# A change to a kernel

A Trainium2 kernel in Tile for eight cores. Each change is traced through the code before it is run; then its result is given, and at the end why.

## The inputs

From the reference program:

~~~python
kernel_name = 'mk_adaln_d1_jaxref_r4_e1c3d7'
~~~

The reference program's inputs, by name, type and shape, before any split over the cores:

~~~text
L0_attn_X: bfloat16 [4, 1024, 512]
L0_attn_Wq: bfloat16 [512, 512]
L0_attn_bq: bfloat16 [512]
L0_attn_Wk: bfloat16 [512, 512]
L0_attn_bk: bfloat16 [512]
L0_attn_Wv: bfloat16 [512, 512]
L0_attn_bv: bfloat16 [512]
L0_attn_Wo: bfloat16 [512, 512]
L0_attn_bo: bfloat16 [512]
L0_ffn_gate_w: bfloat16 [512, 64]
L0_ffn_bias: bfloat16 [64]
L0_ffn_w_gate: bfloat16 [64, 512, 192]
L0_ffn_w_up: bfloat16 [64, 512, 192]
L0_ffn_w_down: bfloat16 [64, 192, 512]
L0_ffn_ws_gate: bfloat16 [512, 192]
L0_ffn_ws_up: bfloat16 [512, 192]
L0_ffn_ws_down: bfloat16 [192, 512]
L0_c: bfloat16 [4, 512]
L0_wmod: bfloat16 [512, 3072]
~~~

## The kernel

This version passes the check below. Parts that the changes do not touch are left out, as marked.

~~~python
import numpy as np
import ml_dtypes
from concourse import mybir, bass
F32 = mybir.dt.float32
BF = mybir.dt.bfloat16
F16 = mybir.dt.float16
I32 = mybir.dt.int32
U32 = mybir.dt.uint32
ACT = mybir.ActivationFunctionType
OP = mybir.AluOpType
AX = mybir.AxisListType
GRP = [list(range(8))]
ALL8 = ("core_a", "core_b", "hbm")
def input_shard_spec():
    return {
        "L0_attn_X": (("core_a", "core_b"), None, None),
        "L0_attn_Wq": ("hbm", None),
        "L0_attn_Wk": ("hbm", None),
        "L0_attn_Wv": ("hbm", None),
        "L0_attn_bq": ("hbm",),
        "L0_attn_bk": ("hbm",),
        "L0_attn_bv": ("hbm",),
# ... lines 23 to 27 left out
from concourse.libnrt import CoreAddress, get_dma_mask_from_physical, logical_to_physical_core_id
def exchange(tc, out, in_, rearrange=None, repeat=None):
    with tc.collective(replica_groups=GRP, shared_outs=[out], sems=1) as cc:
        (recv,) = cc.sems
        n = cc.remote_dma_broadcast_einops(out, in_, remote_sem=recv, rearrange=rearrange, repeat=repeat)
        cc.wait_inc(recv, n, acquire=[out])
def kernel(tc, ins, outs):
# ... lines 35 to 41 left out
    def const(pool, name, arr, dt, eng=None):
        npdt = {F32: np.float32, BF: bfnp, F16: np.float16}[dt]
        t = nc.inline_tensor(np.ascontiguousarray(arr.astype(npdt)), name="c_" + name)
        s = pool.tile(list(arr.shape), dt, name=name)
        (eng or nc.sync).dma_start(s[:], t[:])
        return s
    import contextlib
    import itertools
    with contextlib.ExitStack() as st:
        keep = st.enter_context(tc.sbuf_pool(name="keep", bufs=1))
        ps = st.enter_context(tc.psum_pool(name="ps", bufs=2))
        dram = st.enter_context(tc.tile_pool(name="dram", bufs=1, space=bass.MemoryType.DRAM))
        def psm():
            return ps.tile([128, 512], F32, name="sm", bufs=3)
        modb = keep.tile([128, 4, 2048], F32, name="modb")
        x_all = keep.tile([128, 8, 512], BF, name="x_all")
        WoT = keep.tile([128, 4, 512], BF, name="WoT")
        o_all = [keep.tile([128, 8, 128], F16, name=f"o_all{h}") for h in range(2)]
        s1 = contextlib.ExitStack()
        p1 = s1.enter_context(tc.sbuf_pool(name="ph1", bufs=1))
        s0 = contextlib.ExitStack()
        p0 = s0.enter_context(tc.sbuf_pool(name="ph0", bufs=1, side="right"))
        w2 = s0.enter_context(tc.sbuf_pool(name="w2", bufs=2, side="right"))
        mh = keep.tile([128, 8], F32, name="mh")
        nc.vector.memset(mh[:], -0.5)
        wz = p0.tile([128, 512], BF, name="wz")
        nc.vector.memset(wz[:], 0.0)
        dmy2 = p0.tile([128, 8], F32, name="dmy2")
        nc.scalar.activation(dmy2[:], mh[:], ACT.Exp)
        c_sb = p0.tile([4, 512], BF, name="c_sb")
        nc.sync.dma_start(c_sb[:], g["c"][:, :])
        qi = np.arange(128)
        NEG = -1e30
        cst = np.concatenate([np.eye(128), np.where(qi[None, :] > qi[:, None], NEG, 0.0), np.where(qi[:, None] > qi[None, :], NEG, 0.0)], axis=1)
        cb3 = const(keep, "cb3", cst, BF)
        ib, mS, mT = cb3[:, 0:128], cb3[:, 128:256], cb3[:, 256:384]
        x_sb = p0.tile([128, 8, 512], BF, name="x_sb")
        xr = g["X"][0].rearrange("(t p) d -> p t d", p=128)
        nc.sync.dma_start(x_sb[:, 0:2], xr[:, 0:2])
        wm = p0.tile([128, 4, 384], BF, name="wm")
# ... lines 82 to 85 left out
        for nm in ("Wk", "Wq", "Wv"):
            w_sb[nm] = p0.tile([128, 2, 512], BF, name=nm + "s")
            nc.sync.dma_start(w_sb[nm][:], g[nm][:, :].rearrange("(o p) d -> p o d", p=128))
        bqk = p0.tile([128, 2, 2], BF, name="bqk")
# ... lines 90 to 92 left out
        if_ = keep.tile([128, 128], F32, name="if_")
        ih = keep.tile([128, 128], F16, name="ih")
        nc.gpsimd.tensor_copy(if_[:], ib)
        nc.gpsimd.tensor_copy(ih[:], ib)
        dmy = p0.tile([128, 8], F32, name="dmy")
        nc.gpsimd.memset(dmy[:], 1.0)
        nc.gpsimd.tensor_tensor(dmy[:], dmy[:], mh[:], OP.pow)
        warm = ps.tile([128, 512], F32, name="tr", bufs=1)
# ... lines 101 to 104 left out
        pt = ps.tile([128, 4, 4], BF, name="sm", bufs=3)
        for i in range(4):
            nc.tensor.transpose(pt[:, i, :], c_sb[:, i * 128:i * 128 + 128], ib[0:4, 0:4])
        cT = p0.tile([128, 16], F32, name="cT")
        nc.vector.tensor_copy(cT[:], pt[:].rearrange("p k b -> p (k b)"))
        e0 = p0.tile([128, 16], F32, name="e0")
# ... lines 111 to 114 left out
        sT = p0.tile([128, 2, 16], BF, name="sT")
# ... lines 116 to 122 left out
        mod_mine = p0.tile([128, 12], F32, name="mod_mine")
        nc.vector.tensor_copy(mod_mine[:], pm[:, 0:12])
        modT = p0.tile([128, 8, 12], F32, name="modT")
        exchange(tc, modT[:], mod_mine[:], repeat="R p f -> S p R f")
        mv = modT[:].rearrange("p r f -> p (r f)").rearrange("p (c b) -> p c b", b=4)
        sc1 = p0.tile([128, 8, 5], F32, name="sc1")
        nc.vector.memset(sc1[:], 0.0)
        nc.vector.tensor_copy(sc1[:, :, 0:4], mv[:, 0:8, :])
        scb = p0.tile([128, 8, 1], F32, name="scb")
        nc.vector.tensor_copy(scb[:], sc1[:, :, bass.ds(my_b, 1)])
        nc.vector.tensor_scalar(scb[:, 4:8, :], scb[:, 4:8, :], 1.0, None, op0=OP.add)
        sah = p0.tile([128, 4, 2], BF, name="sah")
        nc.vector.tensor_copy(sah[:, :, 0:1], scb[:, 0:4, :])
        nc.vector.tensor_tensor(sah[:, :, 1:2], scb[:, 0:4, :], sah[:, :, 0:1], OP.subtract)
        mf = keep.tile([128, 4, 4, 4], F32, name="mf")
        t0 = p0.tile([128, 4, 4], F32, name="t0")
# ... lines 139 to 146 left out
        pf = ps.tile([128, 512], F32, name="tr", bufs=1)
        nc.tensor.transpose(pf[0:64, 0:128], mf[:].rearrange("p s b k -> p (s b k)"), if_[:])
        mfT = p0.tile([64, 128], F32, name="mfT")
        nc.vector.tensor_copy(mfT[:], pf[0:64, 0:128])
        moddram = dram.tile([4, 4, 512], F32, name="moddram")
# ... lines 152 to 160 left out
        for nm in ("Wk", "Wq", "Wv"):
            wt = p0.tile([128, 4, 256], BF, name=nm + "T")
            pt = ps.tile([128, 4, 256], BF, name="sm", bufs=3)
# ... lines 164 to 168 left out
        st6 = p0.tile([128, 8, 6], F32, name="st6")
        mvr = p0.tile([128, 8, 2], F32, name="mvr")
        rstd = p0.tile([128, 8], F32, name="rstd")
        nmr = p0.tile([128, 8], F32, name="nmr")
        hhi = [p0.tile([128, 4, 512], F16, name=f"hhi{n}") for n in range(2)]
        hlo = [p0.tile([128, 4, 512], F16, name=f"hlo{n}") for n in range(2)]
        xn = [p0.tile([128, 512], F32, name="xn", bufs=8) for t in range(8)]
        for n in range(2):
# ... lines 177 to 188 left out
            for k in range(4):
                if k % 2 == 0:
                    ptw = ps.tile([128, 2, 512], F32, name="big", bufs=2)
                pt = ptw[:, k % 2, :]
                for t in range(4):
                    nc.tensor.transpose(pt[:, t * 128:t * 128 + 128], xn[4 * n + t][:, k * 128:k * 128 + 128], if_[:])
                nc.scalar.activation(hhi[n][:, k, :], pt, ACT.Identity, scale=scb[:, 4 + k, :])
                nc.vector.scalar_tensor_tensor(hlo[n][:, k, :], pt, scb[:, 4 + k, :], hhi[n][:, k, :], OP.mult, OP.subtract)
        sc = float(32.0 ** -0.25)
        pb = psm()
        for qk, nm in ((0, "Wq"), (1, "Wk")):
            for o in range(2):
                for k in range(4):
                    nc.tensor.matmul(pb[:, (qk * 2 + o) * 2:(qk * 2 + o) * 2 + 2], wT[nm][:, k, o * 128:o * 128 + 128], sah[:, k, :], start=k == 0, stop=k == 3, skip_group_check=True)
        bqs = p0.tile([128, 2, 2], F32, name="bqs")
        nc.vector.tensor_reduce(bqs[:].rearrange("p a b -> p (a b)"), pb[:, 0:8].rearrange("p (a b) -> p a b", b=2), axis=AX.X, op=OP.add)
        nc.vector.tensor_tensor(bqs[:], bqs[:], bqk[:], OP.add)
        nc.vector.tensor_scalar(bqs[:], bqs[:], sc, None, op0=OP.mult)
        sar = p0.tile([128, 4, 2, 128], BF, name="sar")
        for k in range(4):
            nc.gpsimd.tensor_copy(sar[:, k], sah[:, k, :].unsqueeze(2).to_broadcast([128, 2, 128]))
        o_mine = [p1.tile([128, 8, 128], F16, name=f"o_mine{h}") for h in range(2)]
        QS = [p1.tile([128, 4, 1024], F16, name=f"QS{o}") for o in range(2)]
        KS = [p1.tile([128, 4, 1024], F16, name=f"KS{o}") for o in range(2)]
        qn = [p1.tile([128, 1024], F16, name=f"qn{o}") for o in range(2)]
        kn = [p1.tile([128, 1024], F16, name=f"kn{o}") for o in range(2)]
        V = p1.tile([128, 8, 8, 33], F16, name="V")
        ql = [p0.tile([128, 1024], F16, name=f"ql{i}") for i in range(4)]
        one_d = nc.inline_tensor(np.concatenate([np.ones((1, 4096), np.float16), np.zeros((63, 4096), np.float16)]), name="c_one")
        def proj(o, qk, n):
            nm, nat = (("Wq", qn), ("Wk", kn))[qk]
            pq = psm()
            for i in range(8):
                src = hhi[n] if i < 4 else hlo[n]
                nc.tensor.matmul(pq[:], wT[nm][:, i % 4, o * 128:o * 128 + 128], src[:, i % 4, :], start=i == 0, stop=i == 7)
            sl_ = slice(n * 512, n * 512 + 512)
            nc.scalar.activation(nat[o][:, sl_], pq[:], ACT.Identity, scale=sc, bias=bqs[:, qk, o:o + 1])
            q32 = w2.tile([128, 512], F32, name="q32")
            nc.scalar.activation(q32[:], pq[:], ACT.Identity, scale=sc, bias=bqs[:, qk, o:o + 1])
            nc.gpsimd.tensor_tensor(ql[o * 2 + qk][:, sl_], q32[:], nat[o][:, sl_], OP.subtract)
        def stack(o, qk):
            S, nat = ((QS, qn), (KS, kn))[qk]
            lo = ql[o * 2 + qk]
            dh = dram.tile([128, 1024], F16, name=f"dh{o}{qk}")
            dl = dram.tile([128, 1024], F16, name=f"dl{o}{qk}")
            nc.sync.dma_start(dh[:], nat[o][:])
            nc.sync.dma_start(dl[:], lo[:])
            for j, src in enumerate((dh, dl, dh) if qk == 0 else (dh, dh, dl)):
                nc.sync.dma_start(S[o][j * 32:j * 32 + 32, :, :], src[:].rearrange("(h p) f -> p h f", h=4))
# ... lines 238 to 240 left out
        patx = contextlib.ExitStack()
        pa_ = patx.enter_context(tc.sbuf_pool(name="pat", bufs=2))
        CHB = [[(0, 512, 512)], [(1, 512, 512)], [(2, 512, 512)], [(3, 512, 512)], [(4, 512, 512)], [(5, 640, 384), (7, 896, 128)]]
        CHA = [[(0, 0, 512)], [(1, 128, 384), (3, 384, 128)], [(2, 256, 256), (6, 768, 256)]]
        def row_max(p, order):
            o, pr = p // 2, p % 2
            for qh in order:
                full = o in stacked
                mx = pa_.tile([128, 2, 4, 2], F32, name=f"mxt{qh}")
                for i in range(4 * qh, 4 * qh + 4):
                    W = 128 * (i + 1)
                    for c0 in range(0, W, 512):
                        w = min(512, W - c0)
                        pp = ps.tile([128, 2, 512], F32, name="big", bufs=2)
# ... lines 255 to 261 left out
                        if c0 + w == W:
                            for h in range(2):
                                nc.tensor.matmul(pp[:, h, w - 128:w], ib, mS, start=False, stop=True, skip_group_check=True)
                        nc.vector.tensor_reduce(mx[:, :, i % 4, c0 // 512], pp[:, :, 0:w], axis=AX.X, op=OP.max)
                        yield 0.07 + 2 * w / 960, mx[0:1, 0, i % 4, c0 // 512:c0 // 512 + 1]
                mneg = pa_.tile([128, 8], F32, name="mneg")
                if qh == 0:
                    nc.vector.tensor_scalar(mneg[:], mx[:].rearrange("p h i c -> p (h i) c")[:, :, 0], -1.0, None, op0=OP.mult)
                else:
                    nc.vector.tensor_reduce(mneg[:], mx[:].rearrange("p h i c -> p (h i) c"), axis=AX.X, op=OP.max, negate=True)
                pp = ps.tile([8, 128], F32, name="tr", bufs=1)
                nc.tensor.transpose(pp[0:8, 0:128], mneg[:], if_[:])
                mr = pa_.tile([8, 128], F16, name="mr")
                nc.scalar.copy(mr[:], pp[0:8, 0:128])
                for h in range(2):
                    nc.scalar.dma_start(QS[o][96:97, 2 * pr + h, qh * 512:qh * 512 + 512], mr[4 * h:4 * h + 4, :])
        stacked = set()
        def soft(p):
            o, pr = p // 2, p % 2
            PTs = [pa_.tile([128, 9, 512], F16, name="PT", bufs=3) for _ in range(2)]
            loc = {}
            def chunk(hh, gi, grp):
                hd = 2 * pr + hh
                pp = psm()
                c0 = 0
                for j, q0, w in grp:
                    nc.tensor.matmul(pp[:, c0:c0 + w], KS[o][:, hd, j * 128:j * 128 + 128], QS[o][:, hd, q0:q0 + w],
                                     start=c0 == 0, stop=True, skip_group_check=True)
                    if q0 == j * 128:
                        nc.tensor.matmul(pp[:, c0:c0 + 128], ib, mT, start=False, stop=True, skip_group_check=True)
                    for q in range(q0, q0 + w, 128):
                        loc[(j, q // 128)] = (gi, c0 + q - q0)
                    c0 += w
                nc.scalar.activation(PTs[hh][:, gi, :], pp[:], ACT.Exp)
            for hh in range(2):
                for gi, grp in enumerate(CHB):
                    chunk(hh, gi, grp)
                    yield 0.3
            for hh in range(2):
                for gi, grp in enumerate(CHA):
                    chunk(hh, 6 + gi, grp)
                    yield 0.3
            for hh in range(2):
                po = psm()
                for i in range(8):
                    for j in range(i + 1):
                        gi, c0 = loc[(j, i)]
                        nc.tensor.matmul(po[:, i * 33:i * 33 + 33], PTs[hh][:, gi, c0:c0 + 128], V[:, j, p * 2 + hh, :], start=j == 0, stop=j == i, skip_group_check=True)
                    if i % 2:
                        yield (0.1, 0.2, 0.35, 0.45)[i // 2]
                ou = pa_.tile([128, 8, 33], F32, name="ou")
                nc.scalar.copy(ou[:].rearrange("p i d -> p (i d)"), po[:, 0:264])
                rc = pa_.tile([128, 8, 1], F32, name="rc")
                nc.vector.reciprocal(rc[:], ou[:, :, 32:33])
                c0 = pr * 64 + hh * 32
                nc.gpsimd.tensor_tensor(o_mine[o][:, :, c0:c0 + 32], ou[:, :, 0:32], rc[:].to_broadcast([128, 8, 32]), OP.mult)
        loads = []
        def gated(src):
            if loads:
                dst, el, dr = loads.pop(0)
                nc.gpsimd.tensor_copy(el, src)
                nc.gpsimd.dma_start(dst, dr)
        steps = [0]
        def weave(main, fill, alpha):
            budget = 0.0
            for d, src in main:
                steps[0] += 1
                if steps[0] > 26:
                    gated(src)
                budget += d * alpha
                while budget > 0.0:
                    c = next(fill, None)
                    if c is None:
                        return
                    budget -= c
        def vproj():
# ... lines 338 to 340 left out
            bv2 = p0.tile([128, 256], F32, name="bv2")
            nc.vector.tensor_tensor(bv2[:], pbv[:, 0:256], bv_b[:], OP.add)
            yield 1.0
            for t in range(8):
                pv = psm()
                for i in range(8):
                    src = hhi[t // 4] if i < 4 else hlo[t // 4]
                    nc.tensor.matmul(pv[:, 0:256], src[:, i % 4, (t % 4) * 128:(t % 4) * 128 + 128], wT["Wv"][:, i % 4, :], start=i == 0, stop=i == 7)
                v32 = w2.tile([128, 256], F32, name="v32")
                nc.scalar.copy(v32[:], pv[:, 0:256])
                nc.gpsimd.tensor_tensor(V[:, t, :, 0:32], v32[:].rearrange("p (h d) -> p h d", h=8),
                                        bv2[:].rearrange("p (h d) -> p h d", h=8), OP.add)
                yield 0.53
        def fill0():
            proj(0, 1, 1)
            yield 0.1
            proj(0, 0, 1)
            yield 3.6
            stack(0, 1)
            stack(0, 0)
            stacked.add(0)
            yield from vproj()
            for n in range(2):
                for qk in (1, 0):
                    proj(1, qk, n)
                    yield 2.1
            stack(1, 1)
            stack(1, 0)
            stacked.add(1)
        def maxes():
            for p in range(4):
                yield from row_max(p, (0, 1) if p == 0 else (1, 0))
        for o in range(2):
            nc.sync.dma_start(KS[o][96:128, :, :], one_d[0:32, :])
            nc.sync.dma_start(QS[o][96:128, :, :], one_d[32:64, :])
        bv_b = p0.tile([128, 256], BF, name="bv_b")
        nc.sync.dma_start(bv_b[:], g["bv"][:].unsqueeze(0).to_broadcast([128, 256]))
        main = maxes()
        weave(main, fill0(), 0.8)
        s0.close()
        pw = st.enter_context(tc.sbuf_pool(name="pw", bufs=1, side="right"))
        wg = pw.tile([128, 8, 4, 192], BF, name="wg")
        wu = pw.tile([128, 8, 4, 192], BF, name="wu")
        wd = pw.tile([96, 8, 2, 512], BF, name="wd")
        sg = pw.tile([128, 4, 192], BF, name="sg")
        su = pw.tile([128, 4, 192], BF, name="su")
        sd = pw.tile([96, 2, 512], BF, name="sd")
        for j in range(1, 4):
            loads.append((modb[:, :, j * 512:j * 512 + 512], modb[0:1, 0, j * 512:j * 512 + 1], moddram[j:j + 1, :, :].to_broadcast([128, 4, 512])))
        for t, nm in ((wg, "w_gate"), (wu, "w_up")):
            for e in range(8):
                loads.append((t[:, e], t[0:1, e, 0, 0:1], g[nm][e, :, :].rearrange("(p k) f -> p k f", p=128)))
# ... lines 393 to 402 left out
        dm_e = pad((ae_e[:, None] == np.tile(ar(8), 8)[None, :]) * 1.0)
        dm_a = pad((ae_a[:, None] == np.repeat(ar(12), 8)[None, :]) * 1.0)
        cf = const(pw, "cf", np.concatenate([np.tile(rst.reshape(1, 256), (128, 1)),
                                             np.tile(kbase.reshape(1, 64), (128, 1)), dm_e, dm_a], axis=1), F32)
        rsts, kbs, dme, dma_ = cf[:, 0:256], cf[:, 256:320], cf[0:96, 320:384], cf[0:96, 384:480]
        cbt = const(pw, "cbt", np.concatenate([np.where(qi[:, None] < qi[None, :], 0.0, -1.0), np.ones((128, 128))], axis=1), BF)
        tri, ones = cbt[:, 0:128], cbt[:, 128:256]
        rowid = np.repeat(ar(32)[None, :] * 128 + qi[:, None] - 2048.0, 8, axis=1)
        eind = pad((ae_e[:, None] == ar(8)[None, :]) * 1.0)
        ch = const(pw, "ch", np.concatenate([rowid, eind], axis=1), F16)
        rowc, eindc = ch[:, 0:256], ch[0:96, 256:264]
        gw = keep.tile([128, 4, 64], BF, name="gw")
        bo_b = keep.tile([128, 512], BF, name="bo_b")
        eb_b = keep.tile([128, 64], BF, name="eb_b")
        pat2 = patx.enter_context(tc.sbuf_pool(name="pat2", bufs=1))
        wo_sb = pat2.tile([128, 4, 512], BF, name="wo_sb")
        nc.sync.dma_start(wo_sb[:], g["Wo"][:, :].rearrange("(o p) d -> p o d", p=128))
        nc.sync.dma_start(gw[:], g["gate_w"][:, :].rearrange("(k p) n -> p k n", p=128))
        gwf = keep.tile([128, 4, 64], F32, name="gwf")
        nc.gpsimd.tensor_copy(gwf[:], gw[:])
        ones32 = pat2.tile([128, 128], F32, name="ones32")
        nc.gpsimd.memset(ones32[:], 1.0)
        gp = pat2.tile([128, 4, 4, 64], F32, name="gp")
        gs = pat2.tile([128, 512], F32, name="gs")
        Gh = pw.tile([128, 4, 4, 64], F16, name="Gh")
        Gl = pw.tile([128, 4, 4, 64], F16, name="Gl")
        lgc = pw.tile([128, 2, 4, 64], F32, name="lgc")
        for i, sec in ((1, 1), (0, 2)):
            for b in range(4):
                nc.gpsimd.tensor_tensor(gp[:, :, b], gwf[:], mf[:, sec, b, :].unsqueeze(2).to_broadcast([128, 4, 64]), OP.mult)
            gt = pat2.tile([128, 2, 256], F32, name="gt")
            gk = gp[:].rearrange("p k b e -> p k (b e)")
            nc.gpsimd.tensor_tensor(gt[:], gk[:, 0:2], gk[:, 2:4], OP.add)
            nc.gpsimd.tensor_tensor(gs[:, i * 256:i * 256 + 256], gt[:, 0], gt[:, 1], OP.add)
        nc.gpsimd.tensor_copy(Gh[:], gp[:])
        nc.gpsimd.tensor_tensor(Gl[:], gp[:], Gh[:], OP.subtract)
        def prep_router():
            pc = ps.tile([128, 512], F32, name="tr", bufs=1)
            nc.tensor.matmul(pc[:], ones32[:], gs[:], start=True, stop=True)
            nc.vector.tensor_copy(lgc[:].rearrange("p i b e -> p (i b e)"), pc[:])
            yield 1.0
        def zipped(main, side, skip, every):
            for i, v in enumerate(main):
                yield v
                if i >= skip and i % every == 0:
                    w = next(side, None)
                    if w is not None:
                        yield w
            yield from side
        nc.sync.dma_start(bo_b[:], g["bo"][:].unsqueeze(0).to_broadcast([128, 512]))
        nc.sync.dma_start(eb_b[:], g["bias"][:].unsqueeze(0).to_broadcast([128, 64]))
        xg = pw.tile([128, 4, 512], F32, name="xg")
        pas = []
        def half_wo():
            for b in range(4):
                if b % 2 == 0:
                    pas.append(ps.tile([128, 2, 512], F32, name="big", bufs=2))
                pt = ps.tile([128, 2, 128], F16, name="sm", bufs=3)
                for k in range(2):
                    nc.tensor.transpose(pt[:, k, :], o_all[0][:, 2 * b + k, :], ih[:])
                oT = pw.tile([128, 2, 128], F16, name=f"oTa{b}")
                nc.vector.tensor_copy(oT[:], pt[:])
                for k in range(2):
                    nc.tensor.matmul(pas[b // 2][:, b % 2, :], oT[:, k, :], WoT[:, 2 * k, :], start=k == 0, stop=False, skip_group_check=True)
                yield 1.0
        def prep_wot():
            for kk in range(2):
                pt = ps.tile([128, 2, 512], BF, name="sm", bufs=3)
                for k in range(2):
                    for o in range(4):
                        nc.tensor.transpose(pt[:, k, o * 128:o * 128 + 128], wo_sb[:, o, (kk * 2 + k) * 128:(kk * 2 + k) * 128 + 128], ib)
                nc.scalar.copy(WoT[:, kk * 2:kk * 2 + 2, :], pt[:])
                yield 0.6
        def fill1():
            yield from soft(0)
            yield from soft(1)
            exchange(tc, o_all[0][:], o_mine[0][:], rearrange="R p S f -> S p R f")
            yield from prep_wot()
            for b in range(4):
                nc.gpsimd.tensor_tensor(xg[:, b, :], bo_b[:], modb[:, b, 0:512], OP.mult)
                nc.gpsimd.tensor_tensor(xg[:, b, :], xg[:, b, :], x_all[:, 2 * b, :], OP.add)
            yield from soft(2)
            yield from zipped(soft(3), itertools.chain(half_wo(), prep_router()), 2, 2)
        fill = fill1()
        weave(main, fill, 0.8)
        while loads:
            dst, el, dr = loads.pop(0)
            nc.gpsimd.dma_start(dst, dr)
        for _ in fill:
            pass
        exchange(tc, o_all[1][:], o_mine[1][:], rearrange="R p S f -> S p R f")
        patx.close()
        s1.close()
        p2 = st.enter_context(tc.sbuf_pool(name="ph2", bufs=1, reuse_waits="tile"))
        v2 = st.enter_context(tc.sbuf_pool(name="v2", bufs=2, reuse_waits="tile"))
        Gts = [p2.tile([128, 6, 512], BF, name=f"Gt{i}") for i in range(3)]
        dmy3 = p2.tile([128, 8], F32, name="dmy3")
        nc.scalar.activation(dmy3[:], mh[:], ACT.Sigmoid)
        x1 = xg
        h2T = p2.tile([128, 4, 4, 128], F16, name="h2T")
        sum1 = p2.tile([128, 4], F32, name="sum1")
        ssq = p2.tile([128, 4], F32, name="ssq")
        nmn = p2.tile([128, 4], F32, name="nmn")
        rs2 = p2.tile([128, 4], F32, name="rs2")
        nm2 = p2.tile([128, 4], F32, name="nm2")
        h2d = dram.tile([4, 8, 128, 512], F16, name="h2d")
        cum = p2.tile([128, 256], F32, name="cum")
        lgp = ps.tile([128, 256], F32, name="tr", bufs=1)
        A = {}
        lgf = sb_ = p2.tile([128, 4, 64], F32, name="sb_")
        bas = tmp = p2.tile([128, 4, 64], F32, name="tmp")
        def s1(b):
            pt = ps.tile([128, 2, 128], F16, name="sm", bufs=3)
            for k in range(2):
                nc.tensor.transpose(pt[:, k, :], o_all[1][:, 2 * b + k, :], ih[:])
            A["oT", b] = oT = v2.tile([128, 2, 128], F16, name="oT")
            (nc.vector.tensor_copy if b % 2 else nc.scalar.copy)(oT[:], pt[:])
        def sM(b):
            A["pa", b] = pa = pas[b // 2][:, b % 2, :]
            for k in range(2):
                nc.tensor.matmul(pa, A["oT", b][:, k, :], WoT[:, 2 * k + 1, :], start=False, stop=k == 1, skip_group_check=True)
        def sA(b):
            A["xn", b] = t1 = v2.tile([128, 512], F32, name="x2n", bufs=4)
            nc.vector.tensor_tensor(t1[:], A["pa", b], modb[:, b, 0:512], OP.mult)
            c = slice(b, b + 1)
            nc.vector.scalar_tensor_tensor(x1[:, b, :], t1[:], 1.0, xg[:, b, :], OP.mult, OP.add, accum_out=sum1[:, c])
            nc.vector.tensor_scalar(nmn[:, c], sum1[:, c], -1.0 / 512.0, None, op0=OP.mult)
            nc.scalar.activation(t1[:], x1[:, b, :], ACT.Square, bias=nmn[:, c], accum_out=ssq[:, c])
        def sB(b):
            c = slice(b, b + 1)
            nc.vector.tensor_scalar(rs2[:, c], ssq[:, c], 1.0 / 512.0, 1e-5, op0=OP.mult, op1=OP.add)
            nc.gpsimd.tensor_tensor(rs2[:, c], rs2[:, c], mh[:, c], OP.pow)
            nc.gpsimd.tensor_tensor(nm2[:, c], nmn[:, c], rs2[:, c], OP.mult)
        def sT(b):
            A["pt", b] = pt = ps.tile([128, 512], F32, name="sm", bufs=3)
            for k in range(4):
                nc.tensor.transpose(pt[:, k * 128:k * 128 + 128], x1[:, b, k * 128:k * 128 + 128], if_[:])
            A["hi", b] = hi = v2.tile([128, 512], F16, name="xb", bufs=4)
            nc.scalar.copy(hi[:], pt[:])
        def sL(b):
            A["lo", b] = lo = v2.tile([128, 512], F16, name="xb", bufs=4)
            nc.vector.tensor_tensor(lo[:], A["pt", b][:], A["hi", b][:], OP.subtract)
        def sG(b, part):
            for k in range(4):
                w = A[part, b][:, k * 128:k * 128 + 128]
                for q, G in enumerate((Gh, Gl) if part == "hi" else (Gh,)):
                    nc.tensor.matmul(lgp[:, b * 64:b * 64 + 64], w, G[:, k, b, :], start=part == "hi" and k == 0 and q == 0, stop=part == "lo" and k == 3, skip_group_check=True)
        def sX(b):
            nc.scalar.activation(A["xn", b][:], x1[:, b, :], ACT.Identity, scale=rs2[:, b:b + 1], bias=nm2[:, b:b + 1])
        def sF(b):
            nc.vector.scalar_tensor_tensor(bas[:, b, :], lgc[:, 0, b, :], nm2[:, b:b + 1], lgc[:, 1, b, :], OP.mult, OP.add)
            nc.vector.scalar_tensor_tensor(lgf[:, b, :], lgp[:, b * 64:b * 64 + 64], rs2[:, b:b + 1], bas[:, b, :], OP.mult, OP.add)
        def sm(b):
            hm = A["xn", b]
            nc.gpsimd.tensor_tensor(hm[:], hm[:], modb[:, b, 1024:1536], OP.mult)
        def sh(b):
            A["h2", b] = h2 = v2.tile([128, 512], F16, name="h2", bufs=4)
            nc.gpsimd.tensor_tensor(h2[:], A["xn", b][:], modb[:, b, 512:1024], OP.add)
        def s5(b):
            share(b, h2d[b], A["h2", b][:], repeat="R p f -> S R p f")
        def share(i, dst, src, **kw):
            n = cc.remote_dma_broadcast_einops(dst, src, remote_sem=cc.sems[i], **kw)
            cc.wait_inc(cc.sems[i], n, acquire=[dst])
        oall3 = v2.tile([128, 8, 512], BF, name="oall", bufs=1)
        nc.gpsimd.memset(oall3[:], 0.0)
        sa_ = p2.tile([96, 2, 512], BF, name="sa_")
        pgs = {}
        def h2_t(b):
            pt = ps.tile([128, 4, 128], F16, name="sm", bufs=3)
            for k in range(4):
                nc.tensor.transpose(pt[:, k, :], A["h2", b][:, k * 128:k * 128 + 128], ih[:])
            nc.scalar.copy(h2T[:, :, b, :], pt[:])
        def shared(f, u, half):
            if f not in pgs:
                pgs[f] = ps.tile([128, 1024], F32, name="big", bufs=2)
            w, c = (sg, su)[u], u * 512 + half * 256
            for k in range(4):
                nc.tensor.matmul(pgs[f][0:96, c:c + 256], w[:, k, f * 96:f * 96 + 96], h2T[:, k, 2 * half:2 * half + 2].rearrange("p b t -> p (b t)"),
                                 start=k == 0, stop=k == 3, skip_group_check=True)
        sgm = p2.tile([128, 4, 64], F32, name="sgm")
        selR = p2.tile([128, 8, 8, 4], BF, name="selR")
        codeR = p2.tile([128, 8, 8, 4], F32, name="codeR")
        Yd = dram.tile([8, 8, 96, 512], BF, name="Yd")
# ... lines 586 to 641 left out
        H = p2.tile([128, 32, 4], F32, name="hi4")
        L = p2.tile([128, 32, 4], F32, name="lo4")
# ... lines 644 to 646 left out
        while n > 1:
            n //= 2
            H2 = p2.tile([128, 32, n], F32, name=f"H{n}")
            L2 = p2.tile([128, 32, n], F32, name=f"L{n}")
            M2 = p2.tile([128, 32, n], F32, name=f"M{n}")
# ... lines 652 to 655 left out
            H, L = H2, L2
        gsc = p2.tile([128, 4, 8], F32, name="gsc")
        nc.vector.tensor_tensor(gsc[:], H[:].rearrange("p (b g) o -> p b (g o)", b=4), L[:].rearrange("p (b g) o -> p b (g o)", b=4), OP.add)
        g8 = p2.tile([128, 4, 8], F32, name="g8")
        pen = p2.tile([128, 4, 8], F32, name="pen")
# ... lines 661 to 665 left out
        t8 = p2.tile([128, 4, 8], F32, name="t8")
        for b in range(4):
            nc.vector.max(t8[:, b, :], tmp[:, b, :])
        selS = p2.tile([128, 8, 8, 4], BF, name="selS")
# ... lines 670 to 683 left out
        smm = p2.tile([128, 4], F32, name="smm")
# ... lines 685 to 693 left out
        pp = ps.tile([128, 2, 256], F32, name="tr", bufs=1)
# ... lines 695 to 702 left out
        pos = p2.tile([128, 256], F32, name="pos")
        nc.vector.tensor_tensor(pos[:].rearrange("p (t e) -> p t e", e=8), cum[:].rearrange("p (e t) -> p t e", e=8), pp[:, 0, 0:256].rearrange("p (t e) -> p t e", e=8), OP.add)
        val = p2.tile([128, 256], F32, name="val")
        nc.vector.scalar_tensor_tensor(v_s(val[:]), v_s(pos[:]), 96.0, ms_, OP.is_lt, OP.mult)
        pv1 = p2.tile([128, 256], F32, name="pv1")
        nc.vector.scalar_tensor_tensor(pv1[:], pos[:], 1.0, val[:], OP.add, OP.mult)
        code = p2.tile([128, 8, 8, 4], F32, name="code")
        nc.scalar.copy(code[:].rearrange("p c e b -> p b (c e)"), v_s(pv1[:]))
        share(5, code_r, code[:].rearrange("p c e b -> p c (e b)"), rearrange="R p S f -> S p R f")
        posi = p2.tile([128, 256], I32, name="posi")
        nc.vector.tensor_scalar(posi[:], pv1[:], -1.0, None, op0=OP.add)
        bmi = p2.tile([128, 256], I32, name="bmi")
        nc.vector.tensor_scalar(bmi[:], posi[:], 7, None, op0=OP.bitwise_and)
        bh = p2.tile([128, 256], F16, name="bh")
        nc.vector.tensor_copy(bh[:], bmi[:])
        ah = p2.tile([128, 256], F16, name="ah")
        nc.vector.tensor_tensor(ah[:], posi[:], bmi[:], OP.subtract)
        oA = p2.tile([128, 32, 12, 8], BF, name="oA")
        Ys = [oA[:].rearrange("p t a e -> p (t a e)")[0:96, i * 512:i * 512 + 512] for i in range(6)] + [p2.tile([96, 512], BF, name=f"Y{i}")[:] for i in (6, 7)]
        oB = p2.tile([128, 32, 8, 8], F16, name="oB")
# ... lines 723 to 727 left out
        for f in range(2):
            ss = v2.tile([128, 512], F32, name="x2n", bufs=4)[0:96, :]
# ... lines 730 to 735 left out
        pr = p2.tile([96, 8, 8], F32, name="pr")
        nc.vector.tensor_tensor(pr[:].rearrange("p j e -> p (j e)"), px[0:96, 0:64], dme, OP.mult)
        slot = p2.tile([96, 8], F32, name="slot")
        nc.vector.tensor_reduce(slot[:], pr[:], axis=AX.X, op=OP.add)
        D = p2.tile([96, 12, 8], F16, name="D")
# ... lines 741 to 743 left out
        idx = p2.tile([96, 8], U32, name="idx")
# ... lines 745 to 748 left out
        B = {}
        def g0(e):
            if e < 4:
                B["xb", e] = xb = v2.tile([128, 512], F16, name="xb", bufs=4)[0:96, :]
            else:
                B["xb", e] = xb = oB[:].rearrange("p t j e -> p (t j e)")[0:96, (e - 4) * 512:(e - 3) * 512]
            nc.gpsimd.indirect_dma_start(out=xb, out_offset=None, in_=h2rows, in_offset=bass.IndirectOffsetOnAxis(ap=idx[:, e:e + 1], axis=0), compute_op=OP.bypass)
        def g0t(e):
            xb = B["xb", e]
            pt = ps.tile([128, 4, 128], F16, name="tr", bufs=1)
            for k in range(4):
                nc.tensor.transpose(pt[:, k, 0:96], xb.rearrange("s (p k) -> s k p", k=4)[:, k, :], ih[0:96, 0:96])
            XT = v2.tile([128, 4, 96], F16, name="XT")
            nc.vector.tensor_copy(XT[:], pt[:, :, 0:96])
            B["XT", e] = XT
        def g1(e):
            XT = B["XT", e]
            B["pg", e] = pg = ps.tile([96, 4, 96], F32, name="big", bufs=2)
            for f in range(4):
                w = wg if f < 2 else wu
                for k in range(4):
                    nc.tensor.matmul(pg[:, f, :], w[:, e, k, (f % 2) * 96:(f % 2) * 96 + 96], XT[:, k, :], start=k == 0, stop=k == 3, skip_group_check=True)
        def g2(e):
            pg = B["pg", e]
            sl = v2.tile([96, 2, 96], F32, name="sl")
            nc.scalar.activation(sl[:], pg[:, 0:2, :], ACT.Sigmoid)
            nc.vector.tensor_tensor(sl[:], sl[:], pg[:, 0:2, :], OP.mult)
            ae = v2.tile([96, 2, 96], BF, name="ae")
# ... lines 777 to 780 left out
            Y = Ys[e]
# ... lines 782 to 811 left out
        k8 = p2.tile([128, 4, 8], F32, name="k8")
        for b in range(4):
            nc.vector.max(k8[:, b, :], kk_[:, b, :])
        has = p2.tile([128, 32], BF, name="has")
# ... lines 816 to 818 left out
        fl = p2.tile([1, 32], I32, name="fl")
        nc.vector.tensor_copy(fl[:], pn[0:1, 0:32])
        kidx = p2.tile([128, 4, 8], U32, name="kidx")
        k8c = p2.tile([128, 4, 8], F32, name="k8c")
        nc.vector.tensor_scalar(k8c[:], k8[:], 2.0, -1.0, op0=OP.max, op1=OP.mult)
        nc.vector.tensor_scalar(kidx[:], k8c[:], 6145.0, None, op0=OP.add)
        for t in Gts[0:2]:
            tc.keep_in_program_order(nc.scalar.activation(t[:].rearrange("p k (c f) -> p (k c) f", f=128), ones.unsqueeze(1).to_broadcast([128, 24, 128]), ACT.Copy, scale=0.0))
        eq_ = v2.tile([128, 512], F32, name="x2n", bufs=4)
        eq = eq_[:, 0:384].rearrange("p (k m) -> p k m", k=6)
        wk = p2.tile([128, 4, 6], F32, name="wk")
        for b in range(4):
            nc.vector.tensor_tensor(eq, kk_[:, b, :].unsqueeze(1).to_broadcast([128, 6, 64]), k8[:, b, 0:6].unsqueeze(2).to_broadcast([128, 6, 64]), OP.is_equal)
            nc.vector.tensor_tensor(eq, eq, sgm[:, b, :].unsqueeze(1).to_broadcast([128, 6, 64]), OP.mult)
            nc.vector.tensor_reduce(wk[:, b, :], eq, axis=AX.X, op=OP.add)
        nc.vector.scalar_tensor_tensor(wk[:], k8[:, :, 0:6], 0.5, wk[:], OP.is_gt, OP.mult)
        nc.vector.tensor_tensor(wk[:], wk[:], smm[:].unsqueeze(2).to_broadcast([128, 4, 6]), OP.mult)
        order = tc.manual_schedule(engines={mybir.EngineType.Pool})
        order.__enter__()
        flags = {(b, k): nc.gpsimd.value_load(fl[0:1, b * 8 + k:b * 8 + k + 1]) for b in (3, 2, 1, 0) for k in (0, 2, 3, 4)}
        tc.keep_in_program_order(nc.vector.memset(Gts[2][:], 0.0))
        Yrows = Yd[:].rearrange("e r p f -> (e r p) f")
        oalls = [x_all[:]] + [t[:].rearrange("p e k f -> p (e k f)")[:, 0:4096].rearrange("p (r f) -> p r f", r=8) for t in (wg, wu)] + [oall3[:]]
        C = {}
        def c1(b):
            C["dg", b] = dg = v2.tile([128, 6, 128], BF, name="dg", bufs=3)
            for k in range(6):
                nc.scalar.activation(dg[:, k, :], ib, ACT.Copy, scale=wk[:, b, k:k + 1])
            C["Gt", b] = Gts[(3 - b) % 3]
        def c1g(b, groups):
            Gt = C["Gt", b]
            def fetch(*ks):
                for k in ks:
                    nc.gpsimd.indirect_dma_start(out=Gt[:, k, :], out_offset=None, in_=Yrows, in_offset=bass.IndirectOffsetOnAxis(ap=kidx[:, b, k:k + 1], axis=0), compute_op=OP.bypass)
            for ks in groups:
                with tc.If(flags[b, ks[0]] > 0):
                    fetch(*ks)
        def c2(b):
# ... lines 857 to 862 left out
            t2 = v2.tile([128, 512], F32, name="x2n", bufs=4)
            nc.vector.tensor_tensor(t2[:], po[:], modb[:, b, 1536:2048], OP.mult)
            om = v2.tile([128, 512], BF, name="om", bufs=4)
            nc.vector.tensor_tensor(om[:], t2[:], x1[:, b, :], OP.add)
            C["om", b] = om
            for arm in tc.SwitchCoreId([mybir.EngineType.Pool]):
# ... lines 869 to 874 left out
                else:
                    if b == 3:
                        cc.wait_entry_barrier(synchronizes=oalls)
                    cc.wait_inc(cc.sems[b], sum(to0(q).bit_count() for q in range(1, 8)), acquire=[oalls[b]])
        def c3(b):
            ob = out[b].rearrange("(r p) f -> p r f", p=128)
            with tc.If(sp_pid == 0):
                nc.sync.dma_start(ob[:, 0], C["om", b][:])
                for r in (slice(1, 5), slice(5, 8)):
                    nc.sync.dma_start(ob[:, r], oalls[b][:, r])
# ... lines 885 to 905 left out
~~~

## The check

Each version is built for the chip and then run in the instruction-level simulator with its race detector on. The run must end, and the outputs must be finite and agree with the reference within bounds. A version can fail by a data race, a semaphore race, a deadlock, NaN or inf, wrong values, a read of memory that it has not written, or a refusal by the build. The simulator fills memory that was never written with NaN and refuses most reads of bytes that still belong to an earlier tile. Tile gives a tile its slot at its first write; tiles of one tag take their slots in the order in which the code first writes them, while other ready work may be reordered; a deadlock over slots is found when the kernel is built. The race detector takes semaphore waits and drains, with what follows from them, as order. Queue order serves between TensorE's matmuls and transposes, except in the row-tile case below; on another engine it does not order a compute instruction's write after an earlier compute instruction's read, whatever the distance. It also counts as data races, when nothing orders them, two engines on one PSUM bank and 32-partition quadrant, reads included; two matmuls from different row tiles of one tiling mode into one bank and quadrant; and two Pool instructions in which different Q7 cores both read or both write the same 16 partitions, the cores being counted from each operand's start partition. A wait on an engine's compute instruction covers its earlier compute instructions. Most reads of SBUF or PSUM bytes last written under another tensor's name are refused, padding included.

## Change 1, to the kernel above

~~~diff
--- before.py
+++ after.py
@@ -56,7 +56,8 @@
         modb = keep.tile([128, 4, 2048], F32, name="modb")
         x_all = keep.tile([128, 8, 512], BF, name="x_all")
         WoT = keep.tile([128, 4, 512], BF, name="WoT")
-        o_all = [keep.tile([128, 8, 128], F16, name=f"o_all{h}") for h in range(2)]
+        o_ab = keep.tile([128, 2, 8, 256], BF, name="o_ab")
+        o_all = [o_ab[:, h] for h in range(2)]
         s1 = contextlib.ExitStack()
         p1 = s1.enter_context(tc.sbuf_pool(name="ph1", bufs=1))
         s0 = contextlib.ExitStack()
@@ -207,12 +208,12 @@
         sar = p0.tile([128, 4, 2, 128], BF, name="sar")
         for k in range(4):
             nc.gpsimd.tensor_copy(sar[:, k], sah[:, k, :].unsqueeze(2).to_broadcast([128, 2, 128]))
-        o_mine = [p1.tile([128, 8, 128], F16, name=f"o_mine{h}") for h in range(2)]
+        o_mine = [p1.tile([128, 8, 256], BF, name=f"o_mine{h}") for h in range(2)]
         QS = [p1.tile([128, 4, 1024], F16, name=f"QS{o}") for o in range(2)]
         KS = [p1.tile([128, 4, 1024], F16, name=f"KS{o}") for o in range(2)]
         qn = [p1.tile([128, 1024], F16, name=f"qn{o}") for o in range(2)]
         kn = [p1.tile([128, 1024], F16, name=f"kn{o}") for o in range(2)]
-        V = p1.tile([128, 8, 8, 33], F16, name="V")
+        V = p1.tile([128, 8, 8, 65], F16, name="V")
         ql = [p0.tile([128, 1024], F16, name=f"ql{i}") for i in range(4)]
         one_d = nc.inline_tensor(np.concatenate([np.ones((1, 4096), np.float16), np.zeros((63, 4096), np.float16)]), name="c_one")
         def proj(o, qk, n):
@@ -306,15 +307,28 @@
                 for i in range(8):
                     for j in range(i + 1):
                         gi, c0 = loc[(j, i)]
-                        nc.tensor.matmul(po[:, i * 33:i * 33 + 33], PTs[hh][:, gi, c0:c0 + 128], V[:, j, p * 2 + hh, :], start=j == 0, stop=j == i, skip_group_check=True)
+                        lhs, vv, c = PTs[hh][:, gi, c0:c0 + 128], V[:, j, p * 2 + hh, :], i * 65
+                        if i < 7:
+                            nc.tensor.matmul(po[:, c:c + 65], lhs, vv, start=j == 0, stop=j == i, skip_group_check=True)
+                        else:
+                            nc.tensor.matmul(po[:, c:c + 33], lhs, vv[:, 0:33], start=j == 0, stop=False, skip_group_check=True)
+                            nc.tensor.matmul(po[:, c:c + 32], lhs, vv[:, 33:65], start=False, stop=j == i, skip_group_check=True)
                     if i % 2:
-                        yield (0.1, 0.2, 0.35, 0.45)[i // 2]
-                ou = pa_.tile([128, 8, 33], F32, name="ou")
-                nc.scalar.copy(ou[:].rearrange("p i d -> p (i d)"), po[:, 0:264])
+                        yield (0.1, 0.2, 0.35, 0.55)[i // 2]
+                eng = nc.vector if p > 1 else nc.gpsimd
+                ou = ous[hh]
+                nc.scalar.copy(ou[:].rearrange("p i d -> p (i d)")[:, 0:488], po[:, 0:488])
                 rc = pa_.tile([128, 8, 1], F32, name="rc")
                 nc.vector.reciprocal(rc[:], ou[:, :, 32:33])
+                o32 = pa_.tile([128, 8, 32], F32, name="o32")
+                eng.tensor_tensor(o32[:], ou[:, :, 0:32], ou[:, :, 33:65], OP.add)
+                eng.tensor_tensor(o32[:], o32[:], rc[:].to_broadcast([128, 8, 32]), OP.mult)
                 c0 = pr * 64 + hh * 32
-                nc.gpsimd.tensor_tensor(o_mine[o][:, :, c0:c0 + 32], ou[:, :, 0:32], rc[:].to_broadcast([128, 8, 32]), OP.mult)
+                nc.scalar.copy(o_mine[o][:, :, c0:c0 + 32], o32[:])
+                eng.tensor_tensor(o_mine[o][:, :, 128 + c0:160 + c0], o32[:], o_mine[o][:, :, c0:c0 + 32], OP.subtract)
+        ous = [pa_.tile([128, 8, 65], F32, name=f"ou{h}", bufs=1) for h in range(2)]
+        for t in ous:
+            nc.gpsimd.memset(t[:, 7, 33:65], 0.0)
         loads = []
         def gated(src):
             if loads:
@@ -347,9 +361,10 @@
                     src = hhi[t // 4] if i < 4 else hlo[t // 4]
                     nc.tensor.matmul(pv[:, 0:256], src[:, i % 4, (t % 4) * 128:(t % 4) * 128 + 128], wT["Wv"][:, i % 4, :], start=i == 0, stop=i == 7)
                 v32 = w2.tile([128, 256], F32, name="v32")
-                nc.scalar.copy(v32[:], pv[:, 0:256])
-                nc.gpsimd.tensor_tensor(V[:, t, :, 0:32], v32[:].rearrange("p (h d) -> p h d", h=8),
-                                        bv2[:].rearrange("p (h d) -> p h d", h=8), OP.add)
+                vh = v32[:].rearrange("p (h d) -> p h d", h=8)
+                nc.vector.tensor_tensor(v32[:], pv[:, 0:256], bv2[:], OP.add)
+                nc.scalar.copy(V[:, t, :, 0:32], vh)
+                nc.gpsimd.tensor_tensor(V[:, t, :, 33:65], vh, V[:, t, :, 0:32], OP.subtract)
                 yield 0.53
         def fill0():
             proj(0, 1, 1)
@@ -457,13 +472,13 @@
             for b in range(4):
                 if b % 2 == 0:
                     pas.append(ps.tile([128, 2, 512], F32, name="big", bufs=2))
-                pt = ps.tile([128, 2, 128], F16, name="sm", bufs=3)
-                for k in range(2):
-                    nc.tensor.transpose(pt[:, k, :], o_all[0][:, 2 * b + k, :], ih[:])
-                oT = pw.tile([128, 2, 128], F16, name=f"oTa{b}")
+                pt = ps.tile([128, 4, 128], BF, name="sm", bufs=3)
+                for k in range(4):
+                    nc.tensor.transpose(pt[:, k, :], o_all[0][:, 2 * b + k % 2, (k // 2) * 128:(k // 2) * 128 + 128], ib)
+                oT = pw.tile([128, 4, 128], BF, name="oTa", bufs=2)
                 nc.vector.tensor_copy(oT[:], pt[:])
-                for k in range(2):
-                    nc.tensor.matmul(pas[b // 2][:, b % 2, :], oT[:, k, :], WoT[:, 2 * k, :], start=k == 0, stop=False, skip_group_check=True)
+                for k in range(4):
+                    nc.tensor.matmul(pas[b // 2][:, b % 2, :], oT[:, k, :], WoT[:, 2 * (k % 2), :], start=k == 0, stop=False, skip_group_check=True)
                 yield 1.0
         def prep_wot():
             for kk in range(2):
@@ -476,7 +491,7 @@
         def fill1():
             yield from soft(0)
             yield from soft(1)
-            exchange(tc, o_all[0][:], o_mine[0][:], rearrange="R p S f -> S p R f")
+            exchange(tc, o_all[0], o_mine[0][:], rearrange="R p S f -> S p R f")
             yield from prep_wot()
             for b in range(4):
                 nc.gpsimd.tensor_tensor(xg[:, b, :], bo_b[:], modb[:, b, 0:512], OP.mult)
@@ -490,7 +505,7 @@
             nc.gpsimd.dma_start(dst, dr)
         for _ in fill:
             pass
-        exchange(tc, o_all[1][:], o_mine[1][:], rearrange="R p S f -> S p R f")
+        exchange(tc, o_all[1], o_mine[1][:], rearrange="R p S f -> S p R f")
         patx.close()
         s1.close()
         p2 = st.enter_context(tc.sbuf_pool(name="ph2", bufs=1, reuse_waits="tile"))
@@ -512,15 +527,15 @@
         lgf = sb_ = p2.tile([128, 4, 64], F32, name="sb_")
         bas = tmp = p2.tile([128, 4, 64], F32, name="tmp")
         def s1(b):
-            pt = ps.tile([128, 2, 128], F16, name="sm", bufs=3)
-            for k in range(2):
-                nc.tensor.transpose(pt[:, k, :], o_all[1][:, 2 * b + k, :], ih[:])
-            A["oT", b] = oT = v2.tile([128, 2, 128], F16, name="oT")
+            pt = ps.tile([128, 4, 128], BF, name="sm", bufs=3)
+            for k in range(4):
+                nc.tensor.transpose(pt[:, k, :], o_all[1][:, 2 * b + k % 2, (k // 2) * 128:(k // 2) * 128 + 128], ib)
+            A["oT", b] = oT = v2.tile([128, 4, 128], BF, name="oT")
             (nc.vector.tensor_copy if b % 2 else nc.scalar.copy)(oT[:], pt[:])
         def sM(b):
             A["pa", b] = pa = pas[b // 2][:, b % 2, :]
-            for k in range(2):
-                nc.tensor.matmul(pa, A["oT", b][:, k, :], WoT[:, 2 * k + 1, :], start=False, stop=k == 1, skip_group_check=True)
+            for k in range(4):
+                nc.tensor.matmul(pa, A["oT", b][:, k, :], WoT[:, 2 * (k % 2) + 1, :], start=False, stop=k == 3, skip_group_check=True)
         def sA(b):
             A["xn", b] = t1 = v2.tile([128, 512], F32, name="x2n", bufs=4)
             nc.vector.tensor_tensor(t1[:], A["pa", b], modb[:, b, 0:512], OP.mult)
@@ -563,8 +578,6 @@
         def share(i, dst, src, **kw):
             n = cc.remote_dma_broadcast_einops(dst, src, remote_sem=cc.sems[i], **kw)
             cc.wait_inc(cc.sems[i], n, acquire=[dst])
-        oall3 = v2.tile([128, 8, 512], BF, name="oall", bufs=1)
-        nc.gpsimd.memset(oall3[:], 0.0)
         sa_ = p2.tile([96, 2, 512], BF, name="sa_")
         pgs = {}
         def h2_t(b):
@@ -838,7 +851,7 @@
         flags = {(b, k): nc.gpsimd.value_load(fl[0:1, b * 8 + k:b * 8 + k + 1]) for b in (3, 2, 1, 0) for k in (0, 2, 3, 4)}
         tc.keep_in_program_order(nc.vector.memset(Gts[2][:], 0.0))
         Yrows = Yd[:].rearrange("e r p f -> (e r p) f")
-        oalls = [x_all[:]] + [t[:].rearrange("p e k f -> p (e k f)")[:, 0:4096].rearrange("p (r f) -> p r f", r=8) for t in (wg, wu)] + [oall3[:]]
+        oalls = [x_all[:]] + [t[:].rearrange("p e k f -> p (e k f)")[:, 0:4096].rearrange("p (r f) -> p r f", r=8) for t in (wg, wu)] + [o_ab[:].rearrange("p h r f -> p (h r f)").rearrange("p (r f) -> p r f", r=8)]
         C = {}
         def c1(b):
             C["dg", b] = dg = v2.tile([128, 6, 128], BF, name="dg", bufs=3)
~~~

### Trace

1. The hunks in order.
- `o_ab` [128,2,8,256] BF in `keep` replaces two [128,8,128] F16 tiles; `o_all[h]` becomes a view.
- `o_mine` becomes [128,8,256] BF; V widens from 33 to 65.
- `soft`: po uses a stride of 65, with two matmuls for i=7; `ous`, `o32` and hi/lo writes into `o_mine` are new.
- `vproj`: the bias add moves to VectorE, and V gets hi and lo parts.
- `half_wo`, `s1`, `sM`: four transposes and four matmuls per b; tag oTa has bufs=2.
- `exchange` takes views.
- `oall3` and its memset go; `oalls[3]` is a view of `o_ab`.

2. PSUM columns of po. Group i starts at c = 65i: 0, 65, ..., 390 (i=6, ending at 455), then 455 for i=7. A full 65 would end at 520 > 512, so i=7 writes 33 columns, 455 to 488, then folds `vv[:, 33:65]` onto 455 to 487. All of this is one 2 KiB bank.

3. Does `start` damage a neighbouring group? `start=j == 0` clears the written-bits over the whole bank, but group i has finished all its j before group i+1 begins, and data are kept. For i=7, j=0: the first matmul clears and overwrites 33 columns, setting their bits; the second, `start=False`, adds onto 32 of them. For j=1..7 both add. The final sum is hi+lo in 455..486 and the denominator in 487. Column 487 never sees `stop=True`; the Trainium skill says last_mm has no observable effect, and the calls carry `skip_group_check=True`.

4. Is every byte of `ou` written before it is read? The copy writes flat 0:488, which is rows 0..6 whole (455) and row 7 columns 0..32. The add reads `ou[:, :, 33:65]`, including row 7 columns 33..64. Those come from `nc.gpsimd.memset(t[:, 7, 33:65], 0.0)` on the same tile, traced before any `soft` body runs (generators run only when pulled, after `ous` is bound). The copy never touches these bytes again, and each tile has its own tag with bufs=1, so the zeros survive all four p. This closes.

5. `ou` reuse over p: soft(1)'s copy into `ous[0]` follows soft(0)'s reads on Pool and DVE. Tile records write-after-read on the tile and inserts the wait. `rc` and `o32` rotate over two slots, each consumed at once.

6. `o_mine` columns: c0 = 0, 32, 64, 96 gives hi 0..127 and lo 128..255, so all 256 are written before the exchange. The lo subtract reads the hi that ScalarE just wrote, a tracked dependence. Operands are all SBUF, starting at partition 0, so GpSimd and VectorE are both legal. For p>1 the engine is VectorE, with both inputs in the same quadrant.

7. V. Who writes column 32? Left-out lines; the diff does not touch them, and the passing code needs ones at that index. Columns 0:32 come from ScalarE and 33:65 from Pool, computed as vh minus the rounded hi. `nc.vector.tensor_tensor(v32[:], pv[:, 0:256], bv2[:], OP.add)` has one PSUM input, which is legal. The old Pool add of bv2 is gone, so the bias is added exactly once.

8. Weave budget. The last yield goes from 0.45 to 0.55, so `fill1` advances more slowly against `maxes()`. `soft(p)` then issues no earlier relative to `row_max(p)`, so the max row at QS partition 96 is still written first. `half_wo` taking both "big" slots also moves later, never before the last row_max on account of this. Yield counts are unchanged, so `zipped` interleaves alike.

9. `half_wo` and `s1` indices. k=0..3 transposes `2b + k % 2`, columns 0:128 (hi, k=0,1) and 128:256 (lo, k=2,3). The matmuls use `WoT[:, 2 * (k % 2), :]`, giving 0, 2, 0, 2, and in `sM` 1, 3, 1, 3. The old code paired rank 2b+k with 2k and 2k+1, so it matches. pt is 4·128·2 = 1024 B, one bank; `ib` is BF like the input, and the output tile is BF. The chain starts at k=0 in `half_wo` and ends at k=3 in `sM`; each b has its own bank. The oTa third tile waits for the matmuls of b=0, already issued earlier, so no cycle.

10. Exchange shapes: out [128,8,256] and in [128,8,256] under "R p S f -> S p R f", with S=R=8. The halves of `o_ab` are disjoint bytes.

11. `oalls[3]` over `o_ab`: 2·8·256 = 4096 = 8·512, contiguous, BF. Could a peer write while `s1` still reads half 1? The collective's list `oalls` already holds x_all, wg and wu, which are read earlier in the same way. The opening of that collective is left out. The readers of `o_ab` (`half_wo` and `s1`, all b) precede the routing and experts. `o_ab` is wholly written by the two exchanges, and c3 reads ranks 1..7, which peers write. The tensor name stays the same. No read of foreign bytes appears.

12. Space, attention phase, bytes per partition before the change.
- keep: 32768+8192+4096+4096+32+768+512+256+256+512+1024+128+1024 = 53664.
- ph1: 4096+16384+16384+8192+4224 = 49280.
- pat: 256+64+512+27648+2112+64 = 30656.
- pat2: 4096+512+4096+2048+2048 = 12800.
- pw: 12288+12288+16384+1536+1536+2048+1920+512+528+2048+2048+2048+8192+2048 = 65424 (ch rounds to 544, +16).
Sum about 211840. After: keep +4096, ph1 +4096 (`o_mine`) +4096 (V), pat +2048 (ou) +2048 (o32), oTa 0, which gives about 228224.

13. Against which limit? The Trainium skill gives 224 KiB active (229376) and about 208 KiB (212992) once the 16 KiB descriptor scratch is taken out. The new sum is above the second and 1152 below the first. Does the passing code show which holds? Its last phase sums to keep 53664 + pw 65440 + v2 about 38144 + ph2 about 54300 = 211548 from printed tiles alone, with well over a hundred lines left out there (`kk_` and others unseen). A few more kilobytes would pass 208 KiB, so the real limit may be above it; lines 35 to 41 are left out too. Cutting oTa to bufs=2 saves exactly the 2048 that would break 229376, which fits a 224 KiB budget. Not proven.

14. Space in the other phases: the projection phase grows by the same amount only if PT is counted beside `ph0`; PT is first written after `s0.close()`. The last phase gains 4096 + 1024 (oT) and loses 8192, so it shrinks.

15. Weighing. Arithmetic, PSUM bits, indices, first writes and reuse close on printed lines, but for V's column 32 and the collective over `o_ab`. The riskiest new access is the read of `ou[:, 7, 33:65]`, closed by the one-time memset. What stays open is space in the attention phase, which would show as a build refusal; behind it, far weaker, is a race on `o_ab` through the unseen collective. The forecast is a pass, with the build as the main doubt.

Verdict before the run: it passes the check (chance of passing: 66 in 100).

### Result

The version was refused by the build.

~~~text
ValueError: Not enough space for pool "pat" with 33.9375 kb per partition, max_allocated=0 in MemoryType.SB. There was 18.96875 kb per partition left
Pool allocated at kernel.py:276
~~~

## Trying a fix

Pool "pat" asks for 33.9375 KiB, 34752 B: 27648 for `PT`, 4160 for `ous`, 2048 for `o32`, 896 for the rest. Only 18.96875 KiB, 19424 B, remain, because "pat" opens while "ph0" and "w2" are open; later first writes do not reduce its reservation. The change adds 4096 B each through `o_ab`, `o_mine`, `V` and "pat": 30656 against 31712 became 34752 against 19424, short by 15328. Step 14 wrongly exempts `PT`. Moving `PT` and `ous` into "pat2", opened after `s0.close()`, cures that phase alone; attention stays 16384 B above the passing version. Dropping `o32` (2048), one `PT` buffer (9216), and placing `gp` and `gt` (6144) in the idle `xg` returns 17408 B and keeps every hi/lo part.

~~~diff
--- before.py
+++ after.py
@@ -280,5 +280,5 @@
         def soft(p):
             o, pr = p // 2, p % 2
-            PTs = [pa_.tile([128, 9, 512], F16, name="PT", bufs=3) for _ in range(2)]
+            PTs = [pat2.tile([128, 9, 512], F16, name="PT", bufs=2) for _ in range(2)]
             loc = {}
             def chunk(hh, gi, grp):
@@ -321,5 +321,5 @@
                 rc = pa_.tile([128, 8, 1], F32, name="rc")
                 nc.vector.reciprocal(rc[:], ou[:, :, 32:33])
-                o32 = pa_.tile([128, 8, 32], F32, name="o32")
+                o32 = ou[:, :, 0:32]
                 eng.tensor_tensor(o32[:], ou[:, :, 0:32], ou[:, :, 33:65], OP.add)
                 eng.tensor_tensor(o32[:], o32[:], rc[:].to_broadcast([128, 8, 32]), OP.mult)
@@ -327,7 +327,4 @@
                 nc.scalar.copy(o_mine[o][:, :, c0:c0 + 32], o32[:])
                 eng.tensor_tensor(o_mine[o][:, :, 128 + c0:160 + c0], o32[:], o_mine[o][:, :, c0:c0 + 32], OP.subtract)
-        ous = [pa_.tile([128, 8, 65], F32, name=f"ou{h}", bufs=1) for h in range(2)]
-        for t in ous:
-            nc.gpsimd.memset(t[:, 7, 33:65], 0.0)
         loads = []
         def gated(src):
@@ -431,4 +428,7 @@
         eb_b = keep.tile([128, 64], BF, name="eb_b")
         pat2 = patx.enter_context(tc.sbuf_pool(name="pat2", bufs=1))
+        ous = [pat2.tile([128, 8, 65], F32, name=f"ou{h}", bufs=1) for h in range(2)]
+        for t in ous:
+            nc.gpsimd.memset(t[:, 7, 33:65], 0.0)
         wo_sb = pat2.tile([128, 4, 512], BF, name="wo_sb")
         nc.sync.dma_start(wo_sb[:], g["Wo"][:, :].rearrange("(o p) d -> p o d", p=128))
@@ -438,5 +438,6 @@
         ones32 = pat2.tile([128, 128], F32, name="ones32")
         nc.gpsimd.memset(ones32[:], 1.0)
-        gp = pat2.tile([128, 4, 4, 64], F32, name="gp")
+        xg = pw.tile([128, 4, 512], F32, name="xg")
+        gp = xg[:, 0:2, :].rearrange("p a f -> p (a f)").rearrange("p (k b e) -> p k b e", k=4, b=4)
         gs = pat2.tile([128, 512], F32, name="gs")
         Gh = pw.tile([128, 4, 4, 64], F16, name="Gh")
@@ -446,5 +447,5 @@
             for b in range(4):
                 nc.gpsimd.tensor_tensor(gp[:, :, b], gwf[:], mf[:, sec, b, :].unsqueeze(2).to_broadcast([128, 4, 64]), OP.mult)
-            gt = pat2.tile([128, 2, 256], F32, name="gt")
+            gt = xg[:, 2, :].rearrange("p (k f) -> p k f", k=2)
             gk = gp[:].rearrange("p k b e -> p k (b e)")
             nc.gpsimd.tensor_tensor(gt[:], gk[:, 0:2], gk[:, 2:4], OP.add)
@@ -467,5 +468,4 @@
         nc.sync.dma_start(bo_b[:], g["bo"][:].unsqueeze(0).to_broadcast([128, 512]))
         nc.sync.dma_start(eb_b[:], g["bias"][:].unsqueeze(0).to_broadcast([128, 64]))
-        xg = pw.tile([128, 4, 512], F32, name="xg")
         pas = []
         def half_wo():
~~~

At its opening "pat" now needs 896 B of 19424. The attention phase totals 1024 B less than in the passing version, and the last phase 3072 B less. Two `PT` buffers suffice, since each reuse waits only for earlier matmuls. `gp` and `gt` are consumed in program order before `xg` gets its own values. What remains is a fault that the refusal hid, chiefly the exchanges into halves of `o_ab` or its reuse in `oalls`, whose collective is not printed. Chance of passing: 75 in 100.

The patched version passed the check.

The patched version passed, so the build's space shortage is cured; it was not run on a chip. By count its attention phase needs 210816 bytes. No run tested the failing version's 228224 bytes there, nor any hunk of the patch alone. The patch gives up the third `PT` slot and the rotating `o32`, and orders `xg` behind `gp` and `gt`. "waits only for earlier matmuls" is inexact: a reused `PT` slot also waits for the earlier `ACT.Exp` writes.

## Why change 1 failed

The rule that decides, which the build's figures fit although no message states it, is that a pool reserves the bytes of all its tiles from the moment it is opened until it is closed. A tile's first write decides when its slot is used, not when the pool takes its space. Before the change, a margin of 1056 bytes at the opening of "pat" protected these lines.

For the limit, the printed tiles and the space reported as left make 212760 bytes, against the roughly 208 KiB that the Trainium skill calls usable. Part of the difference is padding.

The same rule governs the attention phase, where step 12's sum of 228224 is also above 208 KiB. No run showed that second excess on its own.

On a chip. The build refuses this version, so no program exists and nothing reaches a chip.

The trace in hindsight. Step 14 went wrong: "the projection phase grows by the same amount only if PT is counted beside `ph0`; PT is first written after `s0.close()`". It took a tile's first write as the moment its pool takes space, and never summed ph0. Nor does the growth hang on `PT`, whose size the change leaves alone: `o_ab`, `o_mine` and `V` add 12288 bytes in keep and ph1, which are open in that phase either way. The printed tiles there already come to about 228088 bytes with pat.

Step 13 also failed. It had 208 KiB and a correct total of 228224, about 15 KiB over, then argued for 224 KiB from a last-phase sum of 211548. That sum lies below the roughly 208 KiB, so it shows nothing about a larger limit. The remark that oTa's `bufs=2` "fits a 224 KiB budget" was reading intent into an edit.

Step 12's figures recount correctly. Step 15 named a build refusal as the main doubt, but only for the attention phase, while the refusal came at the opening of "pat", in the projection phase. The race on `o_ab` that step 15 held far weaker did not appear when the patched version ran.

To carry over. When a change enlarges tiles, sum the pools open together at each pool's opening, counting every tile of a pool for its whole life, and hold the sum to the roughly 208 KiB that the Trainium skill calls usable on trn2.
